# A change to a kernel

A Trainium2 kernel in raw Bass. Each change is traced through the code before it is run; then its result is given, and at the end why.

## The inputs

From the reference program:

~~~python
kernel_name = 'mk_gnn_preln_d2_gnn_r64_707eb5'
~~~

The reference program's inputs, by name, type and shape:

~~~text
x: float32 [100000, 32]
src: int32 [50000]
dst: int32 [50000]
edge_attr_2: float32 [50000, 2]
L0_gnn_weight: float32 [9, 32, 32]
L0_gnn_root_w: float32 [32, 32]
L0_gnn_root_b: float32 [32]
L1_gnn_W_gat: float32 [32, 256]
L1_gnn_att_src: float32 [8, 32]
L1_gnn_att_dst: float32 [8, 32]
L1_gnn_bias_gat: float32 [32]
L1_gnn_w1: float32 [32, 128]
L1_gnn_b1: float32 [128]
L1_gnn_w2: float32 [128, 32]
L1_gnn_b2: float32 [32]
L1_gnn_g1: float32 [32]
L1_gnn_be1: float32 [32]
L1_gnn_g2: float32 [32]
L1_gnn_be2: float32 [32]
~~~

## The kernel

This version passes the check below. Parts that the changes do not touch are left out, as marked.

~~~python
import concourse.bass as bass
from concourse import mybir
from concourse.alu_op_type import AluOpType as ALU
from contextlib import ExitStack
F32 = mybir.dt.float32
I32 = mybir.dt.int32
ACT = mybir.ActivationFunctionType
AX = mybir.AxisListType
N, E, F, H, HID, KS = 100000, 50000, 32, 8, 128, 9
P = 125
TN = N // P
NB, NJ, CE = 5, 5, 16
SE = NJ * CE
# ... lines 14 to 16 left out
W = CE * F
G = CE // 4
# ... lines 19 to 22 left out
ROWS = 128
DMAS = 16 * CE
# ... lines 25 to 30 left out
assert NB * SLOTS * CE == TN and UD + 2 <= NC
# ... lines 32 to 88 left out
def gnn_program(nc, x, src, dst, edge_attr, w0, root_w, root_b, w_gat, att_src, att_dst, bias_gat,
                w1, b1, w2, b2, g1, be1, g2, be2, out):
    x1_table = nc.dram_tensor("x1_table", [N, F], F32, kind="Internal").ap()
# ... lines 92 to 95 left out
    x1_rows = x1_table[0:N, :].rearrange("(p t) f -> p (t f)", p=P)
    out_rows = out.rearrange("(p t) f -> p (t f)", p=P)
    edge_slots = lambda a: a.rearrange("(b p s) -> p b s", b=NB, p=P)
    with ExitStack() as ctx:
        sb = lambda name, shape, dt=F32: ctx.enter_context(nc.sbuf_tensor(name, shape, dt))
        ps = lambda name: ctx.enter_context(nc.psum_tensor(name, [128, 512], F32))
        sem = lambda name: ctx.enter_context(nc.semaphore(name))
# ... lines 103 to 126 left out
        whole = region1[0:33, 5800:5800 + NB * P]
# ... lines 128 to 132 left out
        ring = sb("ring", [128, NJ, W])
        index = sb("index", [128, NJ, CE], I32)
        index_out = sb("index_out", [128, NJ, CE], I32)
# ... lines 136 to 138 left out
        var = sb("var", [128, 5, CE]); std = sb("std", [128, 5, CE]); rstd = sb("rstd", [128, 5, CE])
# ... lines 140 to 148 left out
        ones = sb("ones", [128, 128])
        bias_row = sb("bias_row", [128, 1, W])
        g2_b = sb("g2_b", [128, F]); be2_b = sb("be2_b", [128, F])
        cont = sb("cont", [128, TE]); cont_next = sb("cont_next", [128, TE])
        head = sb("head", [128, TE]); tail = sb("tail", [128, TE])
        degree = sb("degree", [128, TE])
        scatter_to = sb("scatter_to", [128, TE], I32)
        row_cont = sb("row_cont", [33, NB * P]); row_pass = sb("row_pass", [33, NB * P])
        row_pass_back = sb("row_pass_back", [33, NB * P])
        tails = sb("tails", [128, 2 * NB * (F + 1)]); tails_row = sb("tails_row", [33, 1 + P])
        carry_in = sb("carry_in", [33, P]); carry_row = sb("carry_row", [128, P]); carry_last = sb("carry_last", [33, 1])
        carry = sb("carry", [128, 2 * NB * (F + 1)])
        next_i = sb("next_i", [128, NB], I32)
        a_ends, a_in = region2[0:F + 1, 0:1 + 2 * NB * P], region2[0:F + 1, 1280:1280 + NB * P]
        a_carry = region2[0:F + 1, 1920:1920 + NB * P], region2[0:F + 1, 2560:2560 + NB * P]
        def row_values(n):
            r, at = n * P, 10240
            parts = []
            for size in (1 + 2 * r, r + 1, r, r + 1, r):
                parts.append(region2[0:H, at:at + size])
                at += size
            assert at <= 12500
            return parts[0], (parts[1], parts[2]), (parts[3], parts[4])
        T = [ps(f"T{i}") for i in range(2)]
        C = [ps(f"C{i}") for i in range(2)]
        V = [ps(f"V{i}") for i in range(4)]
        VE = [V[0], V[1], T[1]]
        cont_a = V[3][0:P, 0:TE + 1]
        cont_e = C[1][0:P, 0:TE]
        edges_in = sem("edges_in"); ends_in = sem("ends_in")
        boot_dma = sem("boot_dma"); boot_pool = sem("boot_pool"); boot_dve = sem("boot_dve")
        boot_pe = sem("boot_pe"); boot_act = sem("boot_act")
        ring_dma = [sem(f"ring_dma{j}") for j in range(NJ)]
        index_in = [sem(f"index_in{j}") for j in range(NJ)]
        ring_used = sem("ring_used")
        ring_filled = sem("ring_filled")
        nodes_in = [sem(f"nodes_in{j}") for j in range(NJ)]
        nodes_ready = sem("nodes_ready")
        base_ready = sem("base_ready")
        rows_used = sem("rows_used")
        nodes_out = [sem(f"nodes_out{j}") for j in range(NJ)]
        unit_in = [sem(f"unit_in{k}") for k in range(SLOTS)]
        unit_out = [sem(f"unit_out{k}") for k in range(SLOTS)]
        unit_done = sem("unit_done")
        x1_ready = sem("x1_ready")
        x1_saved = [sem(f"x1_saved{j}") for j in range(NJ)]
        rows_landed = [sem(f"rows_landed{j}") for j in range(NJ)]
        base_saved = [sem(f"base_saved{k}") for k in range(2)]
        t_ready = sem("t_ready"); t_done = sem("t_done")
        c_ready = sem("c_ready"); c_done = sem("c_done")
        v_ready = sem("v_ready"); v_done = sem("v_done")
        f_ready = sem("f_ready"); f_done = sem("f_done")
        sq_ready = sem("sq_ready"); var_ready = sem("var_ready"); std_ready = sem("std_ready")
        dve_step = sem("dve_step")
        tails_ready = sem("tails_ready"); carry_ready = sem("carry_ready")
        exp_ready = sem("exp_ready"); ratio_ready = sem("ratio_ready")
        rows_T = sem("rows_T"); open_ready = sem("open_ready"); open_T_ready = sem("open_T_ready")
        cleared = sem("cleared")
        exp_in = sem("exp_in")
        softmax_done = sem("softmax_done")
        sum_ready = sem("sum_ready")
        row_ready = sem("row_ready")
        msgs_done = sem("msgs_done")
        index_set = sem("index_set"); root_b_in = sem("root_b_in"); surplus_in = sem("surplus_in")
        block = ctx.enter_context(nc.Block())
        unit = lambda t, k: t[0:P, k, :]
        squares = lambda k: unit(sq, k) if k < 4 else unit(spare, 0)
        normed = lambda k: unit(hrow, k) if k < 4 else unit(spare, 1)
        summed = unit(spare, 2)
        place = lambda k: nodes[0:P, k // 2, k % 2 * W:(k % 2 + 1) * W]
        BOOT = 0
        @block.sync
        def _(sp):
            n = [0]
            def load(to, frm, done=None, **kw):
                sp.dma_start(to, frm, **kw).then_inc(done or boot_dma, 16)
                n[0] += done is None
            def index_load(of, b, j, done):
                if done is not None:
# ... lines 228 to 238 stand in the diff
                sp.dma_start(nodes[0:P, j, :], x_rows[:, j * 2 * W:(j + 1) * 2 * W]).then_inc(nodes_in[j], 16)
            sp.wait_ge(boot_dve, 1)
            ends = dst.rearrange("(c s) -> s c", s=SE)
            load(row_i[0:1, 0:NB * P], ends[0:1, :], ends_in, allow_slow_non_contiguous=True)
            load(row_i[0:1, NB * P:2 * NB * P], ends[SE - 1:SE, :], ends_in, allow_slow_non_contiguous=True)
            first = ends[0, :].rearrange("(b p) -> p b", b=NB)
            load(next_i[0:P - 1, :], first[1:P, :], ends_in, allow_slow_non_contiguous=True)
            load(next_i[P - 1:P, 0:NB - 1], first[0:1, 1:NB], ends_in, allow_slow_non_contiguous=True)
            load(last_i[0:P, :], dst[E1 - 1:E1].rearrange("(a f) -> a f", a=1).to_broadcast([P, 1]), ends_in)
            sp.wait_ge(boot_pool, 3)
            for t in range(4):
                q = slice(t * F, (t + 1) * F)
                load(w0_in[q, :].rearrange("f (k t o) -> f k t o", k=KS, t=4)[:, :, t, :], w0.rearrange("k f o -> f k o"))
                load(root_bd[q, q], root_w)
                load(gat[q, :], w_gat)
                load(w1_q[q, t, :], w1)
                load(cols[q, 1:2], g1.rearrange("(f a) -> f a", a=1))
                load(cols[q, 2:3], be1.rearrange("(f a) -> f a", a=1))
                load(cols[q, 4:5], b2.rearrange("(f a) -> f a", a=1))
            load(cols[:, 0:1], b1.rearrange("(f a) -> f a", a=1))
            load(w2_c[:, :], w2)
            for k, v in enumerate((att_src, att_dst)):
                load(att[:, k, :], v.rearrange("(a h) f -> a (h f)", a=1).to_broadcast([128, H * F]))
            for k, v in enumerate((g2, be2)):
                load((g2_b, be2_b)[k][0:P, :], v.rearrange("(a f) -> a f", a=1).to_broadcast([P, F]))
            load(bias_row[0:1, 0, 0:F], bias_gat.rearrange("(a f) -> a f", a=1))
            load(nodes[P:P + 1, :, :].rearrange("a j (s f) -> a (j s) f", f=F),
                 root_b.rearrange("(a b f) -> a b f", a=1, b=1).to_broadcast([1, NJ * 2 * CE, F]))
            assert n[0] == N_BOOT, n[0]
# ... lines 268 to 273 stand in the diff
                if more:
                    sp.wait_ge(nodes_out[j], (b + 1) * 32)
                    sp.dma_start(nodes[0:P, j, :], x_rows[:, bass.ds((c + NJ) * 2 * W, 2 * W)]).then_inc(nodes_in[j], 16)
            sp.wait_ge(boot_dve, 2)
# ... lines 278 to 283 stand in the diff
            def unit_load(u, k):
                sp.dma_start(place(k), x1_plain[:, bass.ds(u * W, W)]).then_inc(unit_in[k], 16)
            def unit_store(u, k, count):
                sp.wait_ge(unit_done, count)
                sp.dma_start(out_rows[:, bass.ds(u * W, W)], place(k)).then_inc(unit_out[k], 16)
            for j in range(NJ):
                sp.wait_ge(nodes_out[j], NB * 32)
                for k in range(2 * j, min(2 * j + 2, NU)):
                    unit_load(k, k)
            for k in range(NU, SLOTS):
                unit_load(NB * NU + k - NU, k)
            def b_turn(b, h, at, more):
# ... lines 296 to 301 stand in the diff
                    unit_store(of * NU + k, k, of * NU + k + 1)
                    if more or back and b != NB:
                        sp.wait_ge(unit_out[k], (of + 1) * 16)
                        unit_load((of + 1) * NU + k, k)
                if "e2" in at:
                    j = at["e2"][0]
                    sp.wait_ge(x1_ready, b * NJ + j + 1)
                    sp.dma_start(x1_dst[bass.ds(b * NJ + j, 1), :, :].rearrange("a p w -> (a p) w"), unit(rows_out, j)).then_inc(x1_saved[j], 16)
                if "e4" in at:
                    j, back = at["e4"]
                    c = (b - back) * NJ + j
                    sp.wait_ge(base_ready, c + 1)
                    sp.dma_start(base_dst[bass.ds(c, 1), :, :].rearrange("a p w -> (a p) w"), unit(base_out, j % 2)).then_inc(base_saved[j % 2], 16)
            for h in range(HALVES):
                b_turn(0, h, turn(h, first=True), True)
            with sp.Fori(0, NB - 2) as b:
                for h in range(HALVES):
                    b_turn(b + 1, h, turn(h), True)
            for h in range(HALVES):
                b_turn(NB - 1, h, turn(h), False)
            for h in range(2):
                b_turn(NB, h, turn(h, last=True), False)
            def e_load(c, j):
                sp.dma_start(nodes[0:P, j, 0:W], x1_dst[bass.ds(c, 1), :, :].rearrange("a p w -> (a p) w")).then_inc(nodes_in[j], 16)
                sp.dma_start(nodes[0:P, j, W:2 * W], base_dst[bass.ds(c, 1), :, :].rearrange("a p w -> (a p) w")).then_inc(nodes_in[j], 16)
            def all_stored(slots):
                for k in slots:
                    sp.wait_ge(unit_out[k], 16 * LAST_TURN[k])
            for w in range(NC):
                b, j = divmod(w, NJ)
                if b + 1 < NB:
                    index_load(src, b + 1, j, (2 * NB + b + 1) * DMAS)
                if w == 0:
                    for u in range(3, 4):
                        sp.wait_ge(unit_out[slot_of(u)], 16 * NB)
                        unit_load(NB * NU + u, slot_of(u))
                if "n3" in wave(w):
                    u = wave(w)["n3"]
                    unit_store(NB * NU + u, slot_of(u), NB * NU + u + 1)
                    if u + len(D_SLOTS) < UD:
                        sp.wait_ge(unit_out[slot_of(u)], 16 * turns_of(u))
                        unit_load(NB * NU + u + len(D_SLOTS), slot_of(u))
                if w == JOIN_AT + 1:
                    for k in range(NJ):
                        sp.wait_ge(x1_saved[k], 16 * NB)
                    for k in range(2):
                        sp.wait_ge(base_saved[k], 16 * NB * (3 - k))
                    all_stored(range(6))
                    for k in range(3):
                        e_load(k, k)
                if w == UD + 1:
                    all_stored(range(6, SLOTS))
                    for k in range(3, NJ):
                        e_load(k, k)
            with sp.Fori(0, NB - 1) as b:
                for j in range(NJ):
                    sp.wait_ge(rows_used, b * NJ + j + 1)
                    e_load((b + 1) * NJ + j, j)
            for j in range(NJ):
                sp.wait_ge(ring_dma[j], 4 * NB * DMAS)
        @block.gpsimd
        def _(pool):
            pool.memset(ident[:, :], 0.0).then_inc(boot_pe, 1)
            pool.memset(w0_in, 0.0).then_inc(boot_pool, 1)
            pool.memset(root_bd[:, :], 0.0).then_inc(boot_pool, 1)
            pool.memset(w1_q[:, :, :], 0.0).then_inc(boot_pool, 1)
            pool.wait_ge(boot_pe, 1)
            pool.affine_select(out=ident[:, :], in_=ident[:, :], compare_op=ALU.not_equal, fill=1.0, base=0,
                               pattern=[[-1, 128]], channel_multiplier=1).then_inc(boot_pool, 1)
            pool.wait_ge(boot_pool, 4)
            pool.affine_select(out=ident_bias[:, :], in_=ident[:, :], compare_op=ALU.is_gt, fill=1.0, base=P,
# ... lines 373 to 397 stand in the diff
                for s in range(CE):
                    pool.indirect_dma_start(
# ... lines 400 to 405 stand in the diff
                pool.wait_ge(nodes_out[j], NB * 32)
            with pool.Fori(0, NB - 1) as b:
                for j in range(NJ):
                    scatter_x1(b * NJ + j, j)
                    gather_dst(b + 1, j)
            for j in range(NJ):
                scatter_x1((NB - 1) * NJ + j, j)
            for j in range(NJ):
                pool.wait_ge(rows_landed[j], NB * DMAS)
            gather_phase(x1_table[0:N, :], 2, 2)
            for k in range(SLOTS):
                pool.wait_ge(unit_out[k], 16 * LAST_TURN[k])
            pool.wait_ge(surplus_in, 16)
            for c in range(NC):
                pool.wait_ge(ring_filled, c + 1)
                pool.sem_inc(cleared, 1)
                for s in range(CE):
                    e = c * CE + s
                    pool.indirect_dma_start(
                        out=out[:, :], out_offset=bass.IndirectOffsetOnAxis(ap=scatter_to[0:ROWS, e:e + 1], axis=0),
                        in_=diff[0:ROWS, e * F:(e + 1) * F], in_offset=None,
                        bounds_check=last_row, oob_is_err=False).then_inc(ring_dma[c % NJ], 16)
        @block.tensor
        def _(pe):
            tq, cq, vq, fq = Uses(2), Uses(2), Uses(3), Uses(4)
            mm = nc.tensor.matmul
            pe.sem_inc(ring_used, NJ)
            def transpose(rows, then=None):
                at, bank = tq.next()
                pe.wait_ge(t_done, tq.room)
                for g in range(G):
                    i = nc.tensor.transpose(T[bank][:, g * P:(g + 1) * P], rows[:, g * GF:(g + 1) * GF], ident[0:P, 0:P])
                    i.then_inc(t_ready, 1) if g == G - 1 else None
                return at
            def product(cols_T, right, n=GF, bias=None, plus=None, t_at=None, frees=None):
                at, bank = cq.next()
                pe.wait_ge(c_done, cq.room)
                if t_at is not None:
                    pe.wait_ge(t_done, t_at + 1 + CREDIT)
                if bias is not None:
                    mm(C[bank][0:P, :], ones[:, 0:P], bias_row[:, bias, :], start=True, stop=True, skip_group_check=True)
                if plus is not None:
                    mm(C[bank][0:P, :], ident_bias[0:P + 1, 0:P], plus, start=True, stop=True, skip_group_check=True)
                for g in range(G):
                    i = mm(C[bank][0:P, g * n:(g + 1) * n], cols_T[:, g * P:(g + 1) * P], right,
                           start=bias is None and plus is None, stop=True, skip_group_check=True)
                    if g == 0 and frees is not None:
                        i.then_inc(frees, 1)
                i.then_inc(c_ready, 1)
                return at
            pe.wait_ge(boot_pool, 6)
            pe.wait_ge(boot_dve, 2)
            for m in range(2):
                for q, (lo, hi) in enumerate(((0, 4 * P), (4 * P, NB * P))):
                    to = V[1][0:33, m * 128:m * 128 + P] if q else V[2 * m][0:33, 0:4 * P]
                    mm(to, ones[0:1, 0:33], row_s[0:1, m * NB * P + lo:m * NB * P + hi],
                       start=True, stop=True).then_inc(boot_pe, 1)
            pe.wait_ge(boot_dma, 16 * N_BOOT)
            mm(V[3][:, 256 + GF:257 + GF], w1_q[:, 0, :], cols[:, 4:5], start=True, stop=True)
            nc.tensor.transpose(V[3][:, 256:256 + GF], root_bd[:, :], ident[:, :]).then_inc(boot_pe, 1)
            pe.wait_ge(t_done, CREDIT)
            def hidden(nT, quarters=range(4)):
                for t in quarters:
                    at, bank = fq.next()
                    pe.wait_ge(f_done, fq.room)
                    mm(V[4 - fq.depth + bank][:, 0:WT], w1_q[:, t, :], nT, start=True, stop=True).then_inc(f_ready, 1)
            def back_product(nT):
                at, bank = cq.next()
                pe.wait_ge(c_done, cq.room)
                for g in range(G):
                    mm(C[bank][0:P, g * GF:(g + 1) * GF], nT[:, g * P:(g + 1) * P], center[:, :], start=g == 0, stop=True, skip_group_check=True)
                for t in range(4):
                    pe.wait_ge(f_done, fq.at - 3 + t + 1 + CREDIT)
# ... lines 479 to 500 left out
            def a_wave(jx, jh, jv, b):
# ... lines 502 to 506 left out
                def center_rows(k):
                    if jx is not None:
                        if k == 0:
                            pe.wait_ge(ring_dma[jx], (b + 1) * DMAS)
                        if k == 1:
                            pe.wait_ge(nodes_in[jx], (b + 1) * 16)
                        t = transpose(unit(ring, jx) if k == 0 else nodes[0:P, jx, (k - 1) * W:k * W])
# ... lines 514 to 557 left out
            st_t["h0"] = tq.base - lag_t; st.update({k: cq.base - lag for k, lag in lags.items()})
            a_block(None, False, True)
            st.clear()
            tq.restart()
            pe.wait_ge(tails_ready, 1)
            for k in range(0, 2 * NB, 4):
                at, bank = tq.next()
                pe.wait_ge(t_done, tq.room)
                for i in range(k, min(k + 4, 2 * NB)):
                    tr = nc.tensor.transpose(T[bank][0:F + 1, (i - k) * P:(i - k + 1) * P], tails[0:P, i * (F + 1):(i + 1) * (F + 1)], ident[0:P, 0:P])
                tr.then_inc(t_ready, 1)
            at, bank = tq.next()
            pe.wait_ge(t_done, tq.room)
            pe.wait_ge(carry_ready, 1)
            for i in range(2 * NB):
                tr = nc.tensor.transpose(T[bank][0:P, i * (F + 1):(i + 1) * (F + 1)], a_carry[i // NB][:, (i % NB) * P:(i % NB + 1) * P], ident[0:F + 1, 0:F + 1])
            tr.then_inc(t_ready, 1)
            def b_turn(b, at):
                t = {}
                if "n3" in at:
                    pe.wait_ge(c_done, st["n2"] + 1 + CREDIT)
                    t["n3"] = transpose(unit(hrow, 2))
                if "n2" in at:
                    pe.wait_ge(c_done, st["n1"] + 1 + CREDIT)
                    t["n2"] = transpose(unit(hrow, 1))
                if "e3" in at:
                    j, back = at["e3"]
                    pe.wait_ge(x1_ready, (b - back) * NJ + j + 1)
                    t["e3"] = transpose(unit(rows_out, j))
                if "e4" in at:
                    pe.wait_ge(c_done, st["e3"] + 1 + CREDIT)
                    t["e4"] = transpose(normed(4))
                if "n3" in at:
                    pe.wait_ge(t_done, t["n3"] + 1 + CREDIT)
                    hidden(xT[:, 2, :], (0, 1))
                if "n2" in at:
                    st["n2"] = product(hT[:, 1, :], base_bd[:, :], bias=0, t_at=t["n2"])
                if "e1" in at:
                    j = at["e1"][0]
                    pe.wait_ge(ring_dma[j], (NB + b + 1) * DMAS)
                    t["e1"] = transpose(unit(ring, j))
                if "e2" in at:
                    pe.wait_ge(c_done, st["e1"] + 1 + CREDIT)
                    t["e2"] = transpose(unit(hrow, 0))
                if "n1" in at:
                    k = at["n1"][0]
                    pe.wait_ge(unit_in[k], (b + 1) * 16)
                    t["n1"] = transpose(place(k))
                if "n3" in at:
                    hidden(xT[:, 2, :], (2, 3))
                if "n1" in at:
                    st["n1"] = product(xT[:, 1, :], center[:, :], t_at=t["n1"])
                if "e3" in at:
                    st["e3"] = product(hT[:, 2, :], center[:, :], t_at=t["e3"])
                if "e4" in at:
                    to_T(hT[:, 3, :], base_bd[:, :], bias=0, t_at=t["e4"])
                    product(hT[:, 3, :], att_bd[:, :, :].rearrange("f t h -> f (t h)"), n=8 * H)
                if "e1" in at:
                    st["e1"] = product(xT[:, 0, :], center[:, :], t_at=t["e1"])
                if "e2" in at:
                    product(hT[:, 0, :], root_bd[:, :], plus=ring[0:P + 1, at["e2"][0], :], t_at=t["e2"], frees=ring_used)
# ... lines 619 to 624 stand in the diff
            lags = {k: cq.base + cq.n - at for k, at in st.items()}
            with pe.Fori(0, NB - 1) as b:
                tq.loop(b, B_USES["t"]); cq.loop(b, B_USES["c"]); fq.loop(b, B_USES["f"])
                for k, lag in lags.items():
                    st[k] = cq.base - lag
                for h in range(HALVES):
                    b_turn(b + 1, turn(h))
                tq.end(NB - 1, B_USES["t"]); cq.end(NB - 1, B_USES["c"]); fq.end(NB - 1, B_USES["f"])
            for k, lag in lags.items():
                st[k] = cq.base - lag
            for h in range(2):
                b_turn(NB, turn(h, last=True))
            def ends_T(n, event):
                pe.wait_ge(tails_ready, event)
                for k in range(0, 2 * n, 4):
                    at, bank = tq.next()
                    pe.wait_ge(t_done, tq.room)
                    for i in range(k, min(k + 4, 2 * n)):
                        tr = nc.tensor.transpose(T[bank][0:H, (i - k) * P:(i - k + 1) * P], tails[0:P, i * H:(i + 1) * H], ident[0:P, 0:P])
                    tr.then_inc(t_ready, 1)
            def carries_T(n, event):
                _, _, goes = row_values(n)
                at, bank = tq.next()
                pe.wait_ge(t_done, tq.room)
                pe.wait_ge(carry_ready, event)
                for i in range(2 * n):
                    tr = nc.tensor.transpose(T[bank][0:P, i * H:(i + 1) * H], goes[i // n][:, i % n * P:(i % n + 1) * P], ident[0:H, 0:H])
                tr.then_inc(t_ready, 1)
            def x_tail_T(event):
                at, bank = tq.next()
                pe.wait_ge(t_done, tq.room)
                pe.wait_ge(tails_ready, event)
                nc.tensor.transpose(T[bank][:, 0:P], tails[0:P, 0:128], ident[0:P, 0:P]).then_inc(t_ready, 1)
            def x_carry_T(event):
                at, bank = tq.next()
                pe.wait_ge(t_done, tq.room)
                pe.wait_ge(carry_ready, event)
                nc.tensor.transpose(T[bank][0:P, 0:128], carry_row[:, :], ident[:, :]).then_inc(t_ready, 1)
            def open_sums(c):
                at, bank = cq.next()
                pe.wait_ge(c_done, cq.room)
                for i in range(CE):
                    e = c * CE + i
                    m = mm(C[bank][0:H, 0:F], alpha_open[0:P, e, :], diff[0:P, e * F:(e + 1) * F],
                           start=i == 0, stop=i == CE - 1, skip_group_check=True)
                m.then_inc(c_ready, 1)
            def x_values(t_at, k, g, banks):
                if g == 0:
                    pe.wait_ge(t_done, t_at + 1 + CREDIT)
                for q in range(2):
                    at, bank = vq.next()
                    pe.wait_ge(v_done, vq.room)
                    mm(banks[bank][0:P, :], hT[:, k, g * P:(g + 1) * P], gat_bd[:, q * 512:(q + 1) * 512],
                       start=True, stop=True).then_inc(v_ready, 1)
            def y_rows(y, j, k):
                pe.wait_ge(row_ready, y * NJ + j + 1)
                return transpose(unit(hrow, k))
            def d_wave(w):
                at = wave(w)
                b, j = divmod(w, NJ)
# ... lines 685 to 714 left out
                if not last:
                    pe.wait_ge(ring_dma[j], (2 * NB + b + 1) * DMAS)
                    t["d1"] = transpose(unit(ring, j))
# ... lines 718 to 814 left out
        def _(act):
# ... lines 816 to 985 left out
                hidden()
                square(3)
                root(2)
                exps(EARLY, late, 1)
                affine()
                y_square(1, 3)
                hidden()
                root(3)
                act.wait_ge(ratio_ready, 1)
                nc.scalar.activation(ratio, gap, ACT.Exp).then_inc(exp_ready, 1)
                nc.scalar.activation(own_in, max_in, ACT.Exp, scale=-1.0).then_inc(exp_ready, 1)
                square(3)
                ends_rows(late)
                root(2)
                affine()
                y_square(1, 4)
                hidden()
                root(3); root(2)
                square(3)
                carries_rows(late)
                evac(open_T, rows=F, width=H)
                affine()
                hidden()
                root(3)
                square(3)
            bridge()
            tq.restart(); cq.restart(); fq.restart()
            tq.depth, cq.depth = 1, 1
            def e_block(x_block, y_block):
                x, y = x_block is not None, y_block is not None
                if x:
                    evac(hT[:, DIFF_T[0], :])
                if y:
                    y_square(y_block, 0); root(2)
                for j in range(NJ):
                    more = j + 1 < NJ
                    if y:
                        affine()
                        if j > 0: root(3)
                        hidden()
                    if x and more: evac(hT[:, DIFF_T[j + 1], :])
                    if x_block == EARLY and j == 1: root(3)
                    if y:
                        if more: y_square(y_block, j + 1); root(2)
                        square(3)
                if x_block == EARLY: cq.next()
                if x: x_tail_rows()
                if y: root(3)
                if x: x_carry_rows()
            e_block(EARLY, None)
            for y in range(EARLY, NB):
                e_block(y + 1 if y + 1 < NB else None, y)
        @block.vector
        def _(dve):
            v = nc.vector
            steps = Uses()
            R = NB * P
            tq, cq, vq, nq, rq = Uses(2), Uses(2), Uses(3), Uses(), Uses(2)
            slots = lambda a: a.rearrange("p (s f) -> p s f", f=F)
            wide = lambda a: a.unsqueeze(2).to_broadcast([P, CE, F])
            def step(i):
# ... lines 1047 to 1053 stand in the diff
            dve.sem_inc(v_done, CREDIT)
            dve.sem_inc(msgs_done, CREDIT)
            v.memset(cols[:, 3:4], EPS)
            v.memset(bias_row[:, :, :], 0.0)
            v.memset(next_i[:, :], -1).then_inc(boot_dve, 1)
            for a, value in ((ones, 1.0), (gat_bd, 0.0), (center, 0.0), (att_bd, 0.0), (src_bd, 0.0),
                             (cont, 0.0), (cont_next, 0.0), (row_cont, 0.0), (row_pass, 0.0),
                             (row_pass_back, 0.0), (tails_row, 0.0), (carry_last, 0.0), (tails, 0.0), (carry_row, 0.0)):
                i = v.memset(a[:, :] if len(a.shape) == 2 else a[:, :, :], value)
            step(i)
            for t in range(4):
                q = slice(t * F, (t + 1) * F)
                i = v.memset(center[q, q], 1.0 / F)
            step(i)
            dve.wait_ge(boot_pool, 6)
            step(v.tensor_tensor(center[:, :], ident[:, :], center[:, :], ALU.subtract))
            dve.wait_ge(ends_in, 80)
            v.tensor_copy(row_s, row_i[0:1, :]).then_inc(boot_dve, 1)
            dve.wait_ge(edges_in, 32)
            u = attr[0:P, :]
            hat = hats[0:P, :].rearrange("p (k t a) -> p a k t", a=2, k=3)
            of = lambda k: hats[0:P, k * 2 * TE:(k + 1) * 2 * TE]
            step(v.tensor_scalar(u, u, 1.0, 0.0, ALU.min, ALU.max))
            v.tensor_scalar(of(0), u, -2.0, 1.0, ALU.mult, ALU.add)
            v.tensor_scalar(of(1), u, 0.5, None, ALU.subtract)
            step(v.tensor_scalar(of(2), u, 1.0, 2.0, ALU.subtract, ALU.mult))
            v.tensor_scalar(of(0), of(0), 0.0, None, ALU.max)
            v.tensor_scalar(of(2), of(2), 1.0, 0.0, ALU.add, ALU.max)
            step(v.scalar_tensor_tensor(out=of(1), in0=of(1), scalar=-1.0, in1=of(1), op0=ALU.mult, op1=ALU.max))
            step(v.tensor_scalar(of(1), of(1), -2.0, 1.0, ALU.mult, ALU.add))
            for k in range(KS):
                i = v.tensor_tensor(basis[0:P, :].rearrange("p (s k) -> p s k", k=KS)[:, :, k],
                                    hat[:, 0, k // 3, :], hat[:, 1, k % 3, :], ALU.mult)
            step(i)
            step(v.tensor_copy(dst_f[0:P, :], dst_i[0:P, :]))
            blocks = lambda a: a[0:P, :].rearrange("p (b s) -> p b s", b=NB)
            d = blocks(dst_f)
            same = (d[:, :, 1:SE], d[:, :, 0:SE - 1])
            v.tensor_tensor(blocks(cont)[:, :, 1:SE], *same, ALU.is_equal)
            v.tensor_tensor(blocks(cont_next)[:, :, 0:SE - 1], *same, ALU.is_equal)
            v.tensor_tensor(blocks(head), d, d[:, :, 0:1].to_broadcast([P, NB, SE]), ALU.is_equal)
            v.tensor_tensor(blocks(tail), d, d[:, :, SE - 1:SE].to_broadcast([P, NB, SE]), ALU.is_equal)
            nxt, on, past = hrow[0:P, 0, 0:NB], hrow[0:P, 1, 0:TE], hrow[0:P, 2, 0:TE]
            v.tensor_copy(nxt, next_i[0:P, :])
            step(v.tensor_copy(past, scatter_to[0:P, :]))
            step(v.tensor_copy(on, cont_next[0:P, :]))
            step(v.tensor_tensor(on.rearrange("p (b s) -> p b s", b=NB)[:, :, SE - 1], d[:, :, SE - 1], nxt, ALU.is_equal))
            step(v.tensor_tensor(past, past, dst_f[0:P, :], ALU.subtract))
            step(v.tensor_tensor(past, past, on, ALU.mult))
            step(v.tensor_tensor(past, past, dst_f[0:P, :], ALU.add))
            v.tensor_copy(scatter_to[0:P, :], past)
            last = hrow[0:P, 3, 0:1]
            step(v.tensor_copy(last, last_i[0:P, :]))
            v.tensor_tensor(open_end[0:P, :], dst_f[0:P, 0:EARLY * SE], last.to_broadcast([P, EARLY * SE]), ALU.is_equal)
            dve.wait_ge(boot_pe, 5)
            for m in range(2):
                v.tensor_copy(row_f[:, m * NB * P:m * NB * P + 4 * P], V[2 * m][0:33, 0:4 * P])
                i = v.tensor_copy(row_f[:, m * NB * P + 4 * P:(m + 1) * NB * P], V[1][0:33, m * 128:m * 128 + P])
            step(i)
            v.tensor_tensor(row_cont[:, 1:R], row_f[:, 1:R], row_f[:, R:2 * R - 1], ALU.is_equal)
            step(v.tensor_tensor(whole, row_f[:, 0:R], row_f[:, R:2 * R], ALU.is_equal))
# ... lines 1115 to 1147 left out
            def scan_block(rows, b, on):
                here = bass.ds(b * SE, SE)
# ... lines 1150 to 1155 left out
            def total_block(b):
# ... lines 1157 to 1159 left out
                step(v.scalar_tensor_tensor(out=feature, in0=on.unsqueeze(2).to_broadcast([P, SE, F]), scalar=-1.0, in1=feature,
# ... lines 1161 to 1164 left out
            def make_weights():
# ... lines 1166 to 1177 left out
                step(v.tensor_tensor(heads(tmp), heads(gat[:, :]), mean.unsqueeze(2).to_broadcast([128, H, F]), ALU.subtract))
# ... lines 1179 to 1188 left out
                v.tensor_tensor(w2_c[:, :], w2_c[:, :], m1.to_broadcast([128, F]), ALU.subtract)
# ... lines 1190 to 1192 left out
                step(v.tensor_tensor(bias_row[0:1, 0, 0:F], bias_row[0:1, 0, 0:F], m2.to_broadcast([1, F]), ALU.subtract))
                v.tensor_copy(bias_row[0:1, 0, F:W].rearrange("p (s f) -> p s f", f=F),
                              bias_row[0:1, 0, 0:F].unsqueeze(1).to_broadcast([1, CE - 1, F]))
            def a_wave(x, cv):
                pending = []
                def products_of(g):
                    rq.next()
                    dve.wait_ge(msgs_done, rq.room)
                    for q in range(4):
# ... lines 1202 to 1204 left out
                        v.tensor_tensor(products[0:P, to:to + KS * F].rearrange("p (o k) -> p o k", k=KS),
                                        V[bank][0:P, 0:KS * F].rearrange("p (o k) -> p o k", k=KS),
                                        basis[0:P, bass.ds((cv * CE + 4 * g + q) * KS, KS)].unsqueeze(1).to_broadcast([P, F, KS]),
                                        ALU.mult).then_inc(v_done, 1)
                    pending.append((g, at))
                def sum_of():
                    g, at = pending.pop(0)
                    dve.wait_ge(v_done, at + 1 + CREDIT)
                    v.tensor_reduce(msgs[0:P, bass.ds(cv * W + g * GF, GF)],
# ... lines 1214 to 1245 left out
            step(v.tensor_tensor_scan(degree[0:P, :], cont[0:P, :], ones[0:P, 0:1].to_broadcast([P, TE]), 0.0, ALU.mult, ALU.add))
# ... lines 1247 to 1265 left out
            for d, ends in enumerate((head, tail)):
                step(v.tensor_tensor(masked_degree.rearrange("p (b s) -> p b s", b=NB), by_block(ends),
                                     row_carry[:, d, :, F:F + 1].to_broadcast([P, NB, SE]), ALU.mult))
# ... lines 1269 to 1271 left out
            def finish_rows(x1_part, to, at, signal):
                at_c = rows_over_std(3, at)
                v.tensor_tensor(slots(x1_part), slots(x1_part), be2_b[0:P, :].unsqueeze(1).to_broadcast([P, CE, F]), ALU.add)
                dve.wait_ge(c_done, at_c + 1 + CREDIT)
                step(v.tensor_tensor(slots(unit(hrow, 3)), slots(unit(hrow, 3)), g2_b[0:P, :].unsqueeze(1).to_broadcast([P, CE, F]), ALU.mult))
                v.tensor_tensor(to, x1_part, unit(hrow, 3), ALU.add).then_inc(signal, 1)
            heads_of = lambda a: a[0:P, :].rearrange("p (t h) -> p t h", h=H)
            def logits_dst(c):
                now = bass.ds(c * CE, CE)
                _, rows = bank_ready()
                logits = rows[:, 0:2 * H * CE].rearrange("p (s h) -> p s h", h=2 * H)
# ... lines 1283 to 1287 left out
            def logits_src(c):
                now = bass.ds(c * CE, CE)
                v.tensor_tensor(diff[0:P, bass.ds(c * W, W)], unit(hrow, 0), diff[0:P, bass.ds(c * W, W)], ALU.subtract)
                _, rows = bank_ready()
                bt = heads_of(beta)[:, now, :]
                v.tensor_tensor(bt, rows[:, 0:H * CE].rearrange("p (s h) -> p s h", h=H), bt, ALU.add).then_inc(c_done, 1)
# ... lines 1294 to 1297 left out
            def aggregate(b, c):
                here, rows = bass.ds(c * CE, CE), msgs[0:P, bass.ds(c * W, W)]
                for d, ends in enumerate((head, tail)):
                    step(v.tensor_tensor(slots(summed), carry[0:P, bass.ds((d * NB + b) * (F + 1), F)].unsqueeze(1).to_broadcast([P, CE, F]),
# ... lines 1302 to 1304 left out
            def b_turn(b, at):
# ... lines 1306 to 1308 left out
                if "e3" in at:
# ... lines 1310 to 1312 left out
                    v.tensor_scalar(diff[0:P, bass.ds(((b - back) * NJ + j) * W, W)], normed(4), 0.0, None, ALU.max)
# ... lines 1314 to 1317 left out
                if "e2" in at:
# ... lines 1319 to 1323 left out
                    v.tensor_tensor(unit(rows_out, j), rows, msgs[0:P, bass.ds(c * W, W)], ALU.add).then_inc(c_done, 1)
                    v.tensor_copy(index_out[0:P, j, :], scatter_to[0:P, bass.ds(c * CE, CE)]).then_inc(x1_ready, 1)
# ... lines 1326 to 1379 left out
            def join_slots(a, lo, n, op, event):
                dve.wait_ge(rows_T, 2 * (event - 2) + 2)
                masked = masked_of(n).rearrange("p (b s) h -> p b s h", s=SE)
                for d, mask in enumerate((head, tail)):
                    step(v.tensor_tensor(masked, mask[0:P, lo * SE:(lo + n) * SE].rearrange("p (b s) -> p b s", b=n).unsqueeze(3).to_broadcast([P, n, SE, H]),
                                         carry[0:P, F:F + 2 * n * H].rearrange("p (d b h) -> p d b h", d=2, h=H)[:, d].unsqueeze(2).to_broadcast([P, n, SE, H]),
# ... lines 1386 to 1404 left out
            def x_products(c, g, pending, banks):
                rq.next()
                dve.wait_ge(msgs_done, rq.room)
                for q in range(2):
# ... lines 1409 to 1411 left out
                    v.tensor_tensor(weighted[0:P, to:to + 512].rearrange("p (t o h) -> p t o h", t=2, h=H),
                                    banks[bank][0:P, :].rearrange("p (t o h) -> p t o h", t=2, h=H),
                                    heads_of(beta)[:, c * CE + 4 * g + 2 * q:c * CE + 4 * g + 2 * q + 2, :].unsqueeze(2).to_broadcast([P, 2, F, H]),
# ... lines 1415 to 1435 left out
            def y_sum(y, j):
# ... lines 1437 to 1439 left out
                step(v.tensor_tensor(slots(unit(hrow, 1)), carry[0:P, 0:F].unsqueeze(1).to_broadcast([P, CE, F]),
                                     wide(head[0:P, c * CE:(c + 1) * CE]), ALU.mult))
# ... lines 1442 to 1452 left out
            def block_weights(b):
                weights(b, 1, 0, b, EARLY)
                slots_b = slice(b * SE, (b + 1) * SE)
                v.tensor_tensor(alpha_open[0:P, slots_b, :], slots_of(beta, b, 1), open_end[0:P, slots_b].unsqueeze(2).to_broadcast([P, SE, H]),
                                ALU.mult).then_inc(softmax_done, 1)
            def first_softmax(w):
                b, j = divmod(w, NJ)
                if w > 0 and j == 0:
                    ended = bass.ds((b - 1) * SE, SE)
# ... lines 1462 to 1527 left out
            def bridge():
# ... lines 1529 to 1533 left out
                ended = bass.ds((NB - 1) * SE, SE)
# ... lines 1535 to 1635 left out
_INS = ["x", "src", "dst", "edge_attr_2", "L0_gnn_weight", "L0_gnn_root_w", "L0_gnn_root_b", "L1_gnn_W_gat",
        "L1_gnn_att_src", "L1_gnn_att_dst", "L1_gnn_bias_gat", "L1_gnn_w1", "L1_gnn_b1", "L1_gnn_w2", "L1_gnn_b2",
        "L1_gnn_g1", "L1_gnn_be1", "L1_gnn_g2", "L1_gnn_be2"]
def kernel(**inputs):
# ... lines 1640 to 1648 left out
    out = nc.dram_tensor("out_rows", (N, F), F32, kind="ExternalOutput").ap()
# ... lines 1650 to 1652 left out
~~~

## The check

Each version is built for the chip and then run in the instruction-level simulator with its race detector on. The run must end, and the outputs must be finite and agree with the reference within bounds. A version can fail by a data race, a semaphore race, a deadlock, NaN or inf, wrong values, a read of memory that it has not written, or a refusal by the build. The simulator fills memory that was never written with NaN and refuses most reads of bytes that still belong to an earlier tile.

## Change 1, to the kernel above

~~~diff
--- before.py
+++ after.py
@@ -228,11 +228,11 @@
                     sp.wait_ge(ring_dma[j], done)
                 rows = of.rearrange("(b p j s) -> b p j s", b=NB, p=P, j=NJ)
                 sp.dma_start(index[0:P, j, :], rows[b, :, j, :] if isinstance(b, int) else rows[bass.ds(b, 1), :, j, :]).then_inc(index_in[j], 16)
-            sp.dma_start(ring[P:ROWS, :, :].rearrange("a j (s f) -> a (j s) f", f=F),
-                         root_b.rearrange("(a b f) -> a b f", a=1, b=1).to_broadcast([ROWS - P, NJ * CE, F])).then_inc(root_b_in, 16)
-            sp.wait_ge(index_set, 2)
+            def surplus_of_src(j):
+                sp.dma_start(index[P:ROWS, j, :], src[j * 3 * CE:(j + 1) * 3 * CE].rearrange("(r s) -> r s", r=ROWS - P)).then_inc(index_in[j], 16)
             for j in range(NJ):
                 index_load(src, 0, j, None)
+                surplus_of_src(j)
             load(dst_i[0:P, :].rearrange("p (b s) -> p b s", b=NB), edge_slots(dst), edges_in)
             load(attr[0:P, :].rearrange("p (b s) -> p b s", b=NB), edge_attr.rearrange("(b p s) a -> p b (s a)", b=NB, p=P), edges_in)
             for j in range(NJ):
@@ -268,6 +268,10 @@
             def a_chunk(b, j, more):
                 c = b * NJ + j
                 index_load(src if more else dst, b + 1 if more else 0, j, (b + 1) * DMAS)
+                if not more:
+                    sp.dma_start(index[P:ROWS, j, :], index_out[P:ROWS, j, :]).then_inc(index_in[j], 16)
+                    sp.dma_start(ring[P:ROWS, j, :].rearrange("a (s f) -> a s f", f=F),
+                                 root_b.rearrange("(a b f) -> a b f", a=1, b=1).to_broadcast([ROWS - P, CE, F])).then_inc(root_b_in, 16)
                 sp.wait_ge(nodes_ready, c + 1)
                 for to in (x1_rows, x1_plain):
                     sp.dma_start(to[:, bass.ds(c * 2 * W, 2 * W)], nodes[0:P, j, :]).then_inc(nodes_out[j], 16)
@@ -278,6 +282,7 @@
             with sp.Fori(0, NB - 1) as b:
                 for j in range(NJ):
                     a_chunk(b, j, True)
+            sp.wait_ge(index_set, 1)
             for j in range(NJ):
                 a_chunk(NB - 1, j, False)
             sp.dma_start(region1[P:ROWS, :], x_rows[0:ROWS - P, 0:TE * F]).then_inc(surplus_in, 16)
@@ -296,6 +301,8 @@
                 if "e1" in at:
                     j = at["e1"][0]
                     index_load(dst if more else src, b + 1 if more else 0, j, (NB + b + 1) * DMAS)
+                    if not more:
+                        surplus_of_src(j)
                 if "n3" in at:
                     k, back = at["n3"]
                     of = b - back
@@ -373,25 +380,23 @@
                                pattern=[[0, 128]], channel_multiplier=-1).then_inc(boot_pool, 1)
             pool.iota(scatter_to[:, :], pattern=[[P * SE, NB], [1, SE]], base=N, channel_multiplier=SE).then_inc(boot_pool, 1)
             last_row = pool.to_reg(N - 1)
-            def gather(table, j):
+            def gather(table, j, **bound):
                 pool.sem_inc(cleared, 1)
                 for s in range(CE):
                     pool.indirect_dma_start(
                         out=ring[0:ROWS, j, s * F:(s + 1) * F], out_offset=None, in_=table,
-                        in_offset=bass.IndirectOffsetOnAxis(ap=index[0:ROWS, j, s:s + 1], axis=0),
-                        bounds_check=last_row, oob_is_err=False).then_inc(ring_dma[j], 16)
+                        in_offset=bass.IndirectOffsetOnAxis(ap=index[0:ROWS, j, s:s + 1], axis=0), **bound).then_inc(ring_dma[j], 16)
             def gather_phase(table, phase, used):
                 with pool.Fori(0, NB) as b:
                     for j in range(NJ):
-                        pool.wait_ge(index_in[j], 16 * NB * phase + 16 * (b + 1))
+                        pool.wait_ge(index_in[j], (NB + 1) * 16 * phase + 16 * (b + 2))
                         pool.wait_ge(ring_used, NC * used + b * NJ + j + 1)
                         gather(table, j)
-            pool.wait_ge(root_b_in, 16)
             gather_phase(x[:, :], 0, 0)
             def gather_dst(b, j):
-                pool.wait_ge(index_in[j], 16 * NB + 16 * (b + 1))
+                pool.wait_ge(index_in[j], (NB + 1) * 16 + 16 * (b + 2))
                 pool.wait_ge(ring_used, NC + b * NJ + j + 1)
-                gather(x[:, :], j)
+                gather(x[:, :], j, bounds_check=last_row, oob_is_err=False)
             def scatter_x1(c, j):
                 pool.wait_ge(x1_ready, c + 1)
                 pool.sem_inc(cleared, 1)
@@ -400,6 +405,7 @@
                         out=x1_table[:, :], out_offset=bass.IndirectOffsetOnAxis(ap=index_out[0:ROWS, j, s:s + 1], axis=0),
                         in_=rows_out[0:ROWS, j, s * F:(s + 1) * F], in_offset=None,
                         bounds_check=last_row, oob_is_err=False).then_inc(rows_landed[j], 16)
+            pool.wait_ge(index_set, 1)
             for j in range(NJ):
                 gather_dst(0, j)
             for j in range(NJ):
@@ -619,6 +625,7 @@
                 if "n3" in at:
                     back_product(xT[:, 2, :])
             pe.wait_ge(v_done, 12 * NC + CREDIT)
+            pe.wait_ge(root_b_in, 16 * NJ)
             tq.restart(); cq.restart(); fq.restart()
             for h in range(HALVES):
                 b_turn(0, turn(h, first=True))
@@ -1047,7 +1054,6 @@
                 at, _ = steps.next()
                 i.then_inc(dve_step, 1)
                 dve.wait_ge(dve_step, at + 1)
-            v.memset(index[96:ROWS, :, :], N).then_inc(index_set, 1)
             v.memset(index_out[96:ROWS, :, :], N).then_inc(index_set, 1)
             v.memset(region2[96:ROWS, 5904 + KS * GF:2 * H * TE + NJ * W], 0.0)
             dve.sem_inc(c_done, CREDIT)
~~~

### Trace

1. The hunks, in order.
   - Sync head: drops the early root_b DMA into `ring[P:ROWS]` and the wait `index_set >= 2`. Adds `surplus_of_src(j)`, which writes `index[125:128, j, :]` and raises `index_in[j]`.
   - `a_chunk`, last block: adds a DMA `index_out[P:ROWS]` to `index[P:ROWS]` on `index_in[j]`, and a root_b DMA to `ring[P:ROWS, j]` on `root_b_in`.
   - Sync: `index_set >= 1` before the last block.
   - `b_turn`: `surplus_of_src(j)` when `not more`.
   - Pool: bounds only for `gather_dst`; new `index_in` thresholds; the `root_b_in` wait is gone; `index_set >= 1` before `gather_dst(0, j)`.
   - PE: `root_b_in >= 16 * NJ` before its B turns.
   - DVE: the `index` memset is gone.

2. Shape and source of the surplus load. For j=0 it takes `src[0:48]`, for j=2 `src[96:144]`, for j=4 `src[192:240]`, each as 3 by 16 against `index[125:128, j, :]`, also 3 by 16. `src` is one-dimensional, as `index_load` rearranges it from `(b p j s)`, with 5*125*5*16 = 50000 entries. Slices and types fit, and a DMA may start at partition 125.

3. Is `index` written before the first gather? Rows 0 to 124 come from `index_load(src, 0, j, None)` and rows 125 to 127 from the surplus DMA. `gather_phase(..., 0, 0)` waits for 16*(0+2) = 32 at b=0. Only these two DMAs can have raised the semaphore by then, since the next `index_load` waits on `ring_dma[j] >= 256`, which needs the gather itself. So 32 means both landed, and the removed memset is not needed.

4. Index counts through the phases.
   - Phase 0: totals are 32 at b=0, 64 at b=2 and 96 at b=4; the waits are 16*(b+2), giving 32, 64 and 96.
   - Phase 1: `index_load(dst, 0)` gives 112 and the `index_out` DMA 128; the wait is 96+32 = 128. At b=2 it is 160, at b=4 it is 192.
   - Phase 2: the dst-to-src switch adds 32, giving 224; the wait is 192+32 = 224. Its last wait is 288, and the four later `index_load` calls in the `w` loop supply 64.
   
   No wait is short or unreachable. Whether `turn(h, last=True)` lacks "e1" stands in omitted lines; the existing `index_load` sits under the same condition.

5. Can an index row change under a running gather? In the last block `index_load` first waits `ring_dma[j] >= (b + 1) * DMAS` = 1280, all five phase 0 gathers of slot j. The sentinel DMA follows that wait on the same sequencer. In `b_turn` with b=4 the wait is (5+4+1)*256 = 2560, all phase 1 gathers of the slot. Both close on full completion counts.

6. Does the sentinel DMA read written data? DVE fills `index_out[96:ROWS]` with N and raises `index_set` to 1. Sync waits for 1 before `a_chunk(NB - 1, ...)`. The later DVE copy writes `index_out[0:P, j, :]`, disjoint from 125 to 127. Pool also waits for 1 before its scatters. This closes.

7. Dropping the bounds check. Phase 0 indexes `x` with `src`, phase 2 indexes `x1_table` with `src`, surplus rows included. Those entries are ordinary node numbers, already used by rows 0 to 124. `x1_table` is complete behind the `nodes_out` and `rows_landed` waits. Phase 1 retains the sentinel N, so it keeps `bounds_check=last_row`.

8. Who reads the surplus ring rows? Phase 0 now gathers x rows into `ring[125:128, j]`. The printed phase 0 transpose reads `unit(ring, jx)`, partitions 0 to 124. The reader of row 125 is `plus=ring[0:P + 1, ...]` in B. PE waits `root_b_in >= 80`, which needs all five DMAs, so PE cannot meet old x values there. Phase 2 gathers wait `ring_used` at 50+b*5+j+1, which includes the B uses freed after the `plus` matmul. `root_b` is therefore consumed before phase 2 overwrites it.

9. Is the root_b DMA ordered against Pool's accesses of `ring`? Before it, yes: the 1280 wait of step 5 covers phase 0's writes. After it, the next Pool write is `gather_dst(0, j)`, whose destination is `ring[0:ROWS, j, s * F:(s + 1) * F]`, partitions 0 to 127. Its waits, for j=0:
   - `index_set >= 1`, raised by DVE's memset;
   - `index_in[0] >= 128`, raised by `index_load` and the sentinel DMA, both issued before the root_b DMA;
   - `ring_used >= 25+1`, raised by PE in phase 0, before PE reaches its `root_b_in` wait.
   
   None carries the completion of the root_b DMA. The Trainium skill states that DMAs through the same engine are not ordered, that nothing orders them across the 16 engines, and that the completion semaphore is the ordering available. The two DMAs also come from different issuing queues. The deleted `pool.wait_ge(root_b_in, 16)` ordered this pair; its replacement sits on PE only.

10. Does something indirect order it? Pool's `nodes_out` wait comes after `gather_dst(0, j)` for every j, so it is too late. For b=1, `gather_dst(1, j)` needs `ring_used` from PE's first B use of the slot, behind PE's 80 wait; from there the order is restored. The open pairs are the five slots at b=0, with 16 gathers each. For j=4 the list is the same: index 128, ring_used 30, no root_b.

11. Do those pairs truly overlap? With index N on rows 125 to 127, `bounds_check` drops these rows, so on values the root_b bytes survive in either order and the result would be right. The declared destination nevertheless covers the three rows. The kernel hints how dropped rows count: sync fills `region1[P:ROWS, :]` under `surplus_in`, and Pool waits for it before the final scatter from `diff[0:ROWS, ...]`, whose surplus indices start at N or above. That preparation makes sense if an indirect DMA's declared operand counts in full. The deleted wait in front of phase 0, where all surplus rows were dropped, fits the same reading. If a detector counts only rows that land, the pair is harmless.

12. Could the missing wait hang or change a semaphore's meaning? `root_b_in` totals 80 and PE waits for exactly 80. Sync issues those DMAs after phase 0 gathers, which depend on no B instruction of PE. There is no cycle.

13. Weighing. Counts, initialization, sentinels and values all close. The remaining fault is the write pair on `ring[125:128, j]`: sync's root_b DMA and Pool's `gather_dst(0, j)`, unordered on every schedule, overlapping by declared range though not by landed bytes. A detector working from operand ranges would report it at the start of phase 1, before any output. The forecast is a data race, with real doubt because the rows are skipped.

Verdict before the run: it fails with a data race (chance of passing: 42 in 100).

### Result

The version failed with a data race.

~~~text
RaceCondition: Single-core race (core 0)
WRITE(ring) without proper synchronization with prior op WRITE(ring) that updates root_b_in to 16, but this WRITE only waited on root_b_in >= 0. Both are SDMA packets (numbered per (queue, engine) ring, over the whole run, in the order their producers registered them): prior is packets on HWDGE queue of SP (qSPDynamicHW) engines 0,1,2 (#140 on engine 0); current is packets on SWDGE queue 0 (qPoolDynamic) engines 0,1,2,3,4,5,6,7,8,9,10,11,12,13,14,15 (#400 on engine 0): different DMA queues, and nothing but a waited semaphore orders packets across queues. Remedy: wait the earlier DMA's semaphor [cut]
Prior Instruction I-265 :  SP DMACopy out=[dt.float32@ring_set+320000:[[2560, 3], [32, 16], [1, 32]]] in=[dt.float32@in_L0_gnn_root_b_set:[[0, 3], [0, 16], [1, 32]]] queue=qSPDynamicHW mode=Copy oob_is_err=True cce_op=AluOpType.bypass single_packet=False ant_dge_precooked=True  update:S[root_b_in]+=16
Current Instruction I-1138 :  PL DMACopy out=[dt.float32@ring_set:[[2560, 128], [1, 32]]] in=[dt.float32@in_x_set:[[32, 100000], [1, 32]], dt.int32@index_set:[[80, 128], [1, 1]], R[Pool_val_99999_854]] queue=qPoolDynamic mode=Copy oob_is_err=False cce_op=AluOpType.bypass single_packet=False ant_dge_precooked=False  update:S[ring_dma0]+=16
~~~

## Trying a fix

Step 9 of the trace found this fault. I-265 is sync's root_b DMA into `ring[P:ROWS, 0]`; I-1138 is Pool's first `gather_dst(0, 0)` with `last_row`, which "only waited on root_b_in >= 0". Pool needs the full 80 before all five slots; the message's remedy is cut.

~~~diff
--- before.py
+++ after.py
@@ -407,4 +407,5 @@
                         bounds_check=last_row, oob_is_err=False).then_inc(rows_landed[j], 16)
             pool.wait_ge(index_set, 1)
+            pool.wait_ge(root_b_in, 16 * NJ)
             for j in range(NJ):
                 gather_dst(0, j)
~~~

Five root_b DMAs raise `root_b_in` to 80, so waiting for 80 leaves none in flight and avoids an ambiguous partial count before any phase 1 gather. Sync reaches its fifth DMA through phase 0 gathers and `nodes_ready`, both likely independent of phase 1, so no cycle is expected. The PE wait stays valid. Remaining risk is a fault hidden later, such as in the surplus rows of phase 2, whose counts and waits recount correctly. Chance of passing: 88 in 100.

The patched version passed the check.

The pass confirms that Pool's wait for 80 orders the five root_b DMAs before phase 1; the patched version was not run on a chip. It cures the race but adds more order than needed. "Pool needs the full 80 before all five slots" is too strong: slot j needs only its own DMA, and the shared semaphore makes 80 the plain count. Slot 0's gathers now also wait for `nodes_ready` up to 24. A `root_b_in` per slot, with the waits on Pool and PE changed to match, would avoid that extra order. That `nodes_ready` is independent of phase 1 was a guess at left-out lines.

## Why change 1 failed

The deciding rule is the one the check reports: nothing but a waited semaphore orders packets across queues. The Trainium skill's DMA page agrees. Before the change, one early root_b DMA and a single `pool.wait_ge(root_b_in, 16)` ahead of phase 0 protected every later gather.

On a chip the overlap is likely harmless: index N exceeds `last_row`, and if such rows write nothing, root_b survives either order.

The trace in hindsight. The forecast was right. Step 9 decided it, by listing Pool's three waits and finding none that carries root_b; step 10 ruled out an indirect order at b=0. Step 11 rested on an inference from `surplus_in` and the deleted wait; the failing run settles that doubt, since the gather was charged with its whole declared range. The run names slot 0; the same lines open the pair for slots 1 to 4. The patched version's pass agrees with step 4's index counts, which it left unchanged, and with step 12's finding of no cycle. Step 4 left the "e1" turns to omitted lines.

To carry over. When a DMA that fills spare rows of a buffer moves later in the program, check that the next write from another queue to an overlapping declared range is ordered after that DMA's completion, by its own wait or through another engine, even if its indices skip those rows. A wait on the reading engine orders the two writers only where the second writer in turn waits, directly or through another engine, for something that engine raises after its wait, as `gather_dst(1, j)` does through `ring_used`.
